# Readiness waits and refill schedule for the attention queries computed inside the GRU loop

A Trainium2 kernel in raw Bass, reviewed for correctness before it was run.

## The reference

~~~python
import numpy as np
import jax
import jax.numpy as jnp
def _softmax(x, axis=-1):
    return jax.nn.softmax(x, axis=axis)
def _gelu(x):
    return jax.nn.gelu(x, approximate=True)
def _silu(x):
    return jax.nn.silu(x)
def _sigmoid(x):
    return jax.nn.sigmoid(x)
def _layernorm(x, axis=-1, eps=1e-05):
    m = jnp.mean(x, axis=axis, keepdims=True)
    v = jnp.var(x, axis=axis, keepdims=True)
    return (x - m) / jnp.sqrt(v + eps)
def _scatter_add(tgt, idx, src, axis=0):
    return tgt.at[idx].add(src)
def _segment_sum(src, seg, n):
    return jax.ops.segment_sum(src, seg, n)
kernel_name = 'mk_adaln_attn_ffn_d1_seqx_r8_3fd736'
def setup_inputs(seed: int=0):
    np.random.seed(seed)
    _w = jnp.asarray
    def _rec_inputs():
        import jax
        import jax.numpy as jnp
        _rk = jax.random.key(seed)
        x = -1.394e-06 + 0.9999 * jax.random.normal(jax.random.fold_in(_rk, 1), (4, 256, 256), jnp.float32)
        _lenS = 256 - jax.random.randint(jax.random.fold_in(_rk, 7), (4,), 0, max(1, 256 // 4) + 1, jnp.int32)
        _lenS2 = 256 - jax.random.randint(jax.random.fold_in(_rk, 8), (4,), 0, max(1, 256 // 4) + 1, jnp.int32)
        cond_2048 = -0.00499425 + 1.0058 * jax.random.normal(jax.random.fold_in(_rk, 11), (4, 256), jnp.float32)
        return (x, cond_2048)
    x, cond_2048 = _rec_inputs()
    def _L0_cond_setup():
        import jax, jax.numpy as jnp
        import numpy as np
        B, T, D = (16, 128, 256)
        key = jax.random.key(seed)
        k0, k1, k2, k3 = jax.random.split(key, 4)
        scale = 1.0 / np.sqrt(D)
        return {'initial_state': jax.random.normal(k0, (B, D), jnp.float32), 'inputs': jax.random.normal(k1, (B, T, D), jnp.float32), 'W_ih': jax.random.normal(k2, (D, 3 * D), jnp.float32) * scale, 'W_hh': jax.random.normal(k3, (D, 3 * D), jnp.float32) * scale, 'b_ih': jnp.zeros((3 * D,), jnp.float32), 'b_hh': jnp.zeros((3 * D,), jnp.float32)}
    _L0_cond_all = _L0_cond_setup()
    _L0_cond_in = {k: v for k, v in _L0_cond_all.items() if k in ('W_ih', 'W_hh', 'b_ih', 'b_hh')}
    del _L0_cond_all
    def _L0_attn_setup():
        import jax, jax.numpy as jnp
        import numpy as np
        N_HEADS = 16
        D_HEAD = 128
        D_MODEL = 256
        MAXLEN = 256
        key = jax.random.key(seed)
        ks = jax.random.split(key, 9)
        b, t = (2, 256)
        hd = N_HEADS * D_HEAD
        init = 0.02
        return {'x': jax.random.normal(ks[0], (b, t, D_MODEL), dtype=jnp.float32), 'Wq': jax.random.normal(ks[1], (D_MODEL, hd), dtype=jnp.float32) * init, 'bq': jnp.zeros((hd,), dtype=jnp.float32), 'Wk': jax.random.normal(ks[2], (D_MODEL, hd), dtype=jnp.float32) * init, 'bk': jnp.zeros((hd,), dtype=jnp.float32), 'Wv': jax.random.normal(ks[3], (D_MODEL, hd), dtype=jnp.float32) * init, 'bv': jnp.zeros((hd,), dtype=jnp.float32), 'Wo': jax.random.normal(ks[4], (hd, D_MODEL), dtype=jnp.float32) * init, 'bo': jnp.zeros((D_MODEL,), dtype=jnp.float32)}
    _L0_attn_all = _L0_attn_setup()
    _L0_attn_in = {k: v for k, v in _L0_attn_all.items() if k in ('Wq', 'bq', 'Wk', 'bk', 'Wv', 'bv', 'Wo', 'bo')}
    del _L0_attn_all
    def _L0_cond2_setup():
        import jax, jax.numpy as jnp
        import numpy as np
        HEADS = 16
        EPS = 1e-06
        def _rms_norm(x, g):
            xf = x.astype(jnp.float32)
            y = xf * jax.lax.rsqrt(jnp.mean(xf * xf, axis=-1, keepdims=True) + EPS)
            return y.astype(x.dtype) * g
        key = jax.random.key(seed)
        ks = jax.random.split(key, 6)
        b, n, dim, emb_dim = (4, 256, 256, 256)
        d_head = dim // HEADS
        return {'x': jax.random.normal(ks[0], (b, n, dim), jnp.float32), 'emb': jax.random.normal(ks[1], (b, 1, emb_dim), jnp.float32), 'W_emb': jax.random.normal(ks[2], (emb_dim, 2 * dim), jnp.float32) * emb_dim ** (-0.5), 'b_emb': jnp.zeros((2 * dim,), jnp.float32), 'g_norm': jnp.ones((dim,), jnp.float32), 'W_qkv': jax.random.normal(ks[3], (dim, 3 * dim), jnp.float32) * dim ** (-0.5), 'g_q': jnp.ones((d_head,), jnp.float32), 'g_k': jnp.ones((d_head,), jnp.float32), 'W_out': jax.random.normal(ks[4], (dim, dim), jnp.float32) * dim ** (-0.5)}
    _L0_cond2_all = _L0_cond2_setup()
    _L0_cond2_in = {k: v for k, v in _L0_cond2_all.items() if k in ('W_emb', 'b_emb', 'g_norm', 'W_qkv', 'g_q', 'g_k', 'W_out')}
    del _L0_cond2_all
    def _L0_ffn_setup():
        import jax, jax.numpy as jnp
        import numpy as np
        B, S, H = (4, 128, 256)
        E, K, I, SI = (16, 4, 176, 704)
        def _silu_mul(gu, inter):
            return jax.nn.silu(gu[:, :inter]) * gu[:, inter:]
        key = jax.random.key(seed)
        ks = jax.random.split(key, 7)
        s = 0.02
        return {'hidden_states': jax.random.normal(ks[0], (B, S, H), jnp.float32), 'gate_w': jax.random.normal(ks[1], (E, H), jnp.float32) * s, 'expert_gate_up': jax.random.normal(ks[2], (E, 2 * I, H), jnp.float32) * s, 'expert_down': jax.random.normal(ks[3], (E, H, I), jnp.float32) * s, 'shared_gate_up': jax.random.normal(ks[4], (2 * SI, H), jnp.float32) * s, 'shared_down': jax.random.normal(ks[5], (H, SI), jnp.float32) * s, 'shared_gate_vec': jax.random.normal(ks[6], (1, H), jnp.float32) * s}
    _L0_ffn_all = _L0_ffn_setup()
    _L0_ffn_in = {k: v for k, v in _L0_ffn_all.items() if k in ('gate_w', 'expert_gate_up', 'expert_down', 'shared_gate_up', 'shared_down', 'shared_gate_vec')}
    del _L0_ffn_all
    return {'x': x, 'cond_2048': cond_2048, 'L0_cond_W_ih': _L0_cond_in['W_ih'], 'L0_cond_W_hh': _L0_cond_in['W_hh'], 'L0_cond_b_ih': _L0_cond_in['b_ih'], 'L0_cond_b_hh': _L0_cond_in['b_hh'], 'L0_attn_Wq': _L0_attn_in['Wq'], 'L0_attn_bq': _L0_attn_in['bq'], 'L0_attn_Wk': _L0_attn_in['Wk'], 'L0_attn_bk': _L0_attn_in['bk'], 'L0_attn_Wv': _L0_attn_in['Wv'], 'L0_attn_bv': _L0_attn_in['bv'], 'L0_attn_Wo': _L0_attn_in['Wo'], 'L0_attn_bo': _L0_attn_in['bo'], 'L0_cond2_W_emb': _L0_cond2_in['W_emb'], 'L0_cond2_b_emb': _L0_cond2_in['b_emb'], 'L0_cond2_g_norm': _L0_cond2_in['g_norm'], 'L0_cond2_W_qkv': _L0_cond2_in['W_qkv'], 'L0_cond2_g_q': _L0_cond2_in['g_q'], 'L0_cond2_g_k': _L0_cond2_in['g_k'], 'L0_cond2_W_out': _L0_cond2_in['W_out'], 'L0_ffn_gate_w': _L0_ffn_in['gate_w'], 'L0_ffn_expert_gate_up': _L0_ffn_in['expert_gate_up'], 'L0_ffn_expert_down': _L0_ffn_in['expert_down'], 'L0_ffn_shared_gate_up': _L0_ffn_in['shared_gate_up'], 'L0_ffn_shared_down': _L0_ffn_in['shared_down'], 'L0_ffn_shared_gate_vec': _L0_ffn_in['shared_gate_vec']}
def reference(x, cond_2048, L0_cond_W_ih, L0_cond_W_hh, L0_cond_b_ih, L0_cond_b_hh, L0_attn_Wq, L0_attn_bq, L0_attn_Wk, L0_attn_bk, L0_attn_Wv, L0_attn_bv, L0_attn_Wo, L0_attn_bo, L0_cond2_W_emb, L0_cond2_b_emb, L0_cond2_g_norm, L0_cond2_W_qkv, L0_cond2_g_q, L0_cond2_g_k, L0_cond2_W_out, L0_ffn_gate_w, L0_ffn_expert_gate_up, L0_ffn_expert_down, L0_ffn_shared_gate_up, L0_ffn_shared_down, L0_ffn_shared_gate_vec):
    import jax
    import jax.numpy as jnp
    def _L0_cond_ref(initial_state, inputs, W_ih, W_hh, b_ih, b_hh):
        import jax, jax.numpy as jnp
        import numpy as np
        B, T, D = (16, 128, 256)
        def cell(h, x):
            gi = x @ W_ih + b_ih
            gh = h @ W_hh + b_hh
            i_r, i_z, i_n = jnp.split(gi, 3, axis=-1)
            h_r, h_z, h_n = jnp.split(gh, 3, axis=-1)
            r = jax.nn.sigmoid(i_r + h_r)
            z = jax.nn.sigmoid(i_z + h_z)
            n = jnp.tanh(i_n + r * h_n)
            h_new = (1.0 - z) * n + z * h
            return (h_new, h_new)
        xs = jnp.swapaxes(inputs, 0, 1)
        _, hs = jax.lax.scan(cell, initial_state, xs)
        return jnp.swapaxes(hs, 0, 1)
    def _L0_attn_ref(x, Wq, bq, Wk, bk, Wv, bv, Wo, bo):
        import jax, jax.numpy as jnp
        import numpy as np
        N_HEADS = 16
        D_HEAD = 128
        D_MODEL = 256
        MAXLEN = 256
        b, t, _ = x.shape
        h, dh = (N_HEADS, D_HEAD)
        scale = 1.0 / np.sqrt(dh).astype(np.float32)
        q = (x @ Wq + bq).reshape(b, h, t, dh)
        k = (x @ Wk + bk).reshape(b, t, h, dh).transpose(0, 2, 3, 1)
        v = (x @ Wv + bv).reshape(b, t, h, dh).transpose(0, 2, 1, 3)
        logits = jnp.einsum('bhtd,bhds->bhts', q, k) * scale
        mask = jnp.triu(jnp.full((t, t), -jnp.inf, dtype=x.dtype), k=1)
        weights = jax.nn.softmax(logits + mask, axis=-1)
        out = jnp.einsum('bhts,bhsd->bhtd', weights, v)
        out = out.transpose(0, 2, 1, 3).reshape(b, t, h * dh)
        return out @ Wo + bo
    def _L0_cond2_ref(x, emb, W_emb, b_emb, g_norm, W_qkv, g_q, g_k, W_out):
        import jax, jax.numpy as jnp
        import numpy as np
        HEADS = 16
        EPS = 1e-06
        def _rms_norm(x, g):
            xf = x.astype(jnp.float32)
            y = xf * jax.lax.rsqrt(jnp.mean(xf * xf, axis=-1, keepdims=True) + EPS)
            return y.astype(x.dtype) * g
        b, n, dim = x.shape
        h = HEADS
        d = dim // h
        scale_shift = emb @ W_emb + b_emb
        scale, shift = jnp.split(scale_shift, 2, axis=-1)
        xn = _rms_norm(x, g_norm) * (1.0 + scale) + shift
        qkv = xn @ W_qkv
        qkv = qkv.reshape(b, n, 3, h, d)
        q, k, v = jnp.moveaxis(qkv, 2, 0)
        q = jnp.swapaxes(q, 1, 2)
        k = jnp.swapaxes(k, 1, 2)
        v = jnp.swapaxes(v, 1, 2)
        q = _rms_norm(q, g_q)
        k = _rms_norm(k, g_k)
        logits = jnp.einsum('bhqd,bhkd->bhqk', q, k) * d ** (-0.5)
        attn = jax.nn.softmax(logits, axis=-1)
        o = jnp.einsum('bhqk,bhkd->bhqd', attn, v)
        o = jnp.swapaxes(o, 1, 2).reshape(b, n, dim)
        return o + o @ W_out
    def _L0_ffn_ref(hidden_states, gate_w, expert_gate_up, expert_down, shared_gate_up, shared_down, shared_gate_vec):
        import jax, jax.numpy as jnp
        import numpy as np
        B, S, H = (4, 128, 256)
        E, K, I, SI = (16, 4, 176, 704)
        def _silu_mul(gu, inter):
            return jax.nn.silu(gu[:, :inter]) * gu[:, inter:]
        orig_shape = hidden_states.shape
        x = hidden_states.reshape(-1, H)
        router_logits = x @ gate_w.T
        routing_probs = jax.nn.softmax(router_logits.astype(jnp.float32), axis=-1)
        topk_w, topk_idx = jax.lax.top_k(routing_probs, K)
        topk_w = topk_w / topk_w.sum(axis=-1, keepdims=True)
        topk_w = topk_w.astype(x.dtype)
        combine = (jax.nn.one_hot(topk_idx, E, dtype=x.dtype) * topk_w[..., None]).sum(1)
        shared = _silu_mul(x @ shared_gate_up.T, SI) @ shared_down.T
        shared = shared * jax.nn.sigmoid(x @ shared_gate_vec.T)
        def step(acc, ew):
            w_gu, w_d, cw = ew
            h = _silu_mul(x @ w_gu.T, I)
            return (acc + h @ w_d.T * cw[:, None], None)
        acc0 = jnp.zeros_like(x)
        sparse, _ = jax.lax.scan(step, acc0, (expert_gate_up, expert_down, combine.T))
        return (shared + sparse).reshape(orig_shape)
    x = x + _L0_attn_ref(_L0_cond_ref(cond_2048, x, L0_cond_W_ih, L0_cond_W_hh, L0_cond_b_ih, L0_cond_b_hh), L0_attn_Wq, L0_attn_bq, L0_attn_Wk, L0_attn_bk, L0_attn_Wv, L0_attn_bv, L0_attn_Wo, L0_attn_bo)
    x = x + _L0_ffn_ref(_L0_cond2_ref(x, cond_2048[:, None, :], L0_cond2_W_emb, L0_cond2_b_emb, L0_cond2_g_norm, L0_cond2_W_qkv, L0_cond2_g_q, L0_cond2_g_k, L0_cond2_W_out), L0_ffn_gate_w, L0_ffn_expert_gate_up, L0_ffn_expert_down, L0_ffn_shared_gate_up, L0_ffn_shared_down, L0_ffn_shared_gate_vec)
    return x
_drawn_inputs = setup_inputs
def setup_inputs(seed=0):
    import zlib
    import numpy as np
    out = dict(_drawn_inputs(seed))
    spreads = {'L0_cond_b_ih': (0.0, 0.484),
     'L0_cond_b_hh': (0.0, 0.8),
     'L0_attn_bq': (0.0, 0.8),
     'L0_attn_bk': (0.0, 0.8),
     'L0_attn_bv': (0.0, 0.1),
     'L0_attn_bo': (0.0, 0.1),
     'L0_cond2_b_emb': (0.0, 0.8),
     'L0_cond2_g_norm': (1.0, 0.6),
     'L0_cond2_g_q': (1.0, 0.6),
     'L0_cond2_g_k': (1.0, 0.6)}
    factors = {'L0_cond_W_hh': 3.571,
     'L0_attn_Wq': 8.0,
     'L0_attn_Wk': 8.0,
     'L0_ffn_gate_w': 4.284,
     'L0_ffn_expert_gate_up': 3.33,
     'L0_ffn_expert_down': 3.35,
     'L0_ffn_shared_gate_vec': 4.927}
    for name, (base, spread) in spreads.items():
        noise = np.random.default_rng([zlib.crc32(name.encode()), seed]).standard_normal(out[name].shape)
        drawn = base * np.exp(spread * noise) if base else spread * noise
        out[name] = jnp.asarray(drawn.astype(out[name].dtype))
    for name, factor in factors.items():
        out[name] = (out[name] * factor).astype(out[name].dtype)
    return out
~~~

## The kernel before

This version deadlocked:

~~~text
DeadlockException: Deadlock detected!
simulate(): machine quiescent with 31 timeline(s) still parked — deadlock:
  core 0 I-10287: parked on SemWait { wait: SyncWait { sync_type: semaphore, id: 140, ant_name: Some("q_psum"), wait_mode: sem_ge_imm, wait_value: Some(1), wait_reg: None }, receive_overhead_ns: 8 }
  core 0 I-10288: parked on DeviceAcquire { device: Engine { engine: Activation, component: WAIT_STAGE }, role: OTHER, parts: DeviceParts { mask: 65535, mode: 0 } }
  core 0 I-10290: parked on DeviceAcquire { device: Engine { engine: Activation, component: WAIT_STAGE }, role: OTHER, parts: DeviceParts { mask: 65535, mode: 0 } }
  core 0 I-10292: parked on DeviceAcquire { device: Engine { engine: Activation, component: WAIT_STAGE }, role: OTHER, parts: DeviceParts { mask: 65535, mode: 0 } }
  core 0 I-10294: parked on DeviceAcquire { device: Engine { engine: Activation, component: WAIT_STAGE }, role: OTHER, parts: DeviceParts { mask: 65535, mode: 0 } }
  core 0 I-10296: parked on DeviceAcquire { device: Engine { engine: Activation, component: WAIT_STAGE }, role: OTHER, parts: DeviceParts { mask: 65535, mode: 0 } }
  core 0 I-10297: parked on DeviceAcquire { device: Engine { engine: Activation, component: WAIT_STAGE }, role: OTHER, parts: DeviceParts { mask: 65535, mode: 0 } }
  core 0 I-10299: parked on DeviceAcquire { device: Engine { engine: Activation, component: WAIT_STAGE }, role: OTHER, parts: DeviceParts { mask: 65535, mode: 0 } }
[cut]
~~~

Parts that the change does not touch are left out, as marked.

~~~python
from contextlib import ExitStack
import numpy as np
import concourse.bass as bass
from concourse import mybir
P = 128
F32 = mybir.dt.float32
F32R = mybir.dt.float32r
FP16 = mybir.dt.float16
ACT = mybir.ActivationFunctionType
ALU = mybir.AluOpType
AX = mybir.AxisListType
B, T, D = 4, 256, 256
J = D // P
NT = B * T
TILES = NT // P
HALF = 512
H2, DH2 = 16, 16
TC = T // P
E, TOPK, INTER, SHARED = 16, 4, 176, 704
HID = E * INTER + SHARED
NCH = -(-HID // P)
H1, DH1 = 16, 128
QB = T // H1
LEADING = 2 * QB
LATE = 2
# ... lines 26 to 40 left out
def ahead(nc, stack, tag, shapes, sems, place=None):
    tensors = cut(place, shapes.values()) if place is not None else [
        stack.enter_context(nc.sbuf_tensor(f"{n}_{tag}", s, F32)) for n, s in shapes.items()]
    held = dict(zip(shapes, tensors))
    for name in sems:
        held[name] = stack.enter_context(nc.semaphore(f"{name}_{tag}"))
    return held
def gru_block(nc, dram, wq, gruT, QT, load_ahead):
    WS, HS = 32.0, 16.0
    GS = WS * HS
    with ExitStack() as ctx:
        def sb(name, shape, dt=F32):
            return ctx.enter_context(nc.sbuf_tensor(name, shape, dt))
        def sem(name):
            return ctx.enter_context(nc.semaphore(name))
        x0 = sb("x0", [P, J, B, QB])
        xT = sb("xT", [P, J, B, T])
        x0_part = sb("x0_part", [P, 2, J, B, QB], FP16)
        x_part = sb("x_part", [P, 2, J, B, T], FP16)
        wih = sb("wih", [P, J, 3 * D])
        wih_part = sb("wih_part", [P, 2, J, 3 * D], FP16)
        wq_part = sb("wq_part", [P, 2, H1, J * P], FP16)
        g_part = sb("g_part", [P, 2, J, B, QB], FP16)
        whh = sb("whh", [P, J, 3 * D])
        w_one = sb("w_one", [P, J, 3 * D], FP16)
        w_two = sb("w_two", [P, J, 3 * D], FP16)
        bias_raw = sb("bias_raw", [34, 4 * D])
        bias = sb("bias_rows", [P, 4 * D], FP16)
        const = sb("const", [P, B * QB], FP16)
        condT = sb("condT", [P, J, B])
        hq = sb("hq", [P, 2, 2, 16], FP16)
        H = sb("H", [P, 2, 16])
# ... lines 73 to 78 left out
        q_bank = [ctx.enter_context(nc.psum_tensor(f"gq{i}", [P, HALF], F32)) for i in range(2)]
        R, Z, N = [[ctx.enter_context(nc.psum_tensor(f"g{g}{i}", [P, HALF], F32))
# ... lines 81 to 85 left out
        wih_one, w_one_ready, w_ready = sem("wih_one"), sem("w_one_ready"), sem("w_ready")
        wq_one, wq_ready, g_one, g_ready = sem("wq_one"), sem("wq_ready"), sem("g_one"), sem("g_ready")
        cleared, started = sem("cleared"), sem("started")
        r_psum, z_psum, n_psum = sem("r_psum"), sem("z_psum"), sem("n_psum")
        r_ready, z_sum_ready, z_ready = sem("r_ready"), sem("z_sum_ready"), sem("z_ready")
        t_ready, h_in = sem("t_ready"), sem("h_in")
        q_psum, q_read = sem("q_psum"), sem("q_read")
        h_one, h_new, h_two, h_stored = sem("h_one"), sem("h_new"), sem("h_two"), sem("h_stored")
        def part(par, q):
            return hq[:, par, q, 1::2]
        def state(par):
            return H[:, par, 1::2]
        def query_of(t):
            blk, k = t // QB, t % QB
            place, c = blk + (k >= LATE), (k - LATE) % H1
            return (place, c) if place >= 2 else None
        queries = [t for t in range(T) if query_of(t)]
        block = ctx.enter_context(nc.Block())
        @block.sync
        def _(sp):
            sp.dma_start(whh[:], dram["whh"]).then_inc(loaded["whh"], 16)
            sp.dma_start(x0[:], dram["x0"]).then_inc(loaded["x0"], 16)
            sp.dma_start(wih[:], dram["wih"]).then_inc(loaded["wih"], 16)
            sp.dma_start(condT[:], dram["condT"]).then_inc(loaded["cond"], 16)
            sp.wait_ge(bias_zero, 1)
            for row in (0, 32):
                sp.dma_start(bias_raw[row:row + 2, :], dram["gru_bias"]).then_inc(loaded["bias"], 16)
            sp.dma_start(xT[:].rearrange("p j b t -> p j (b t)"), dram["xT"]).then_inc(loaded["xT"], 16)
            sp.dma_start(wq, dram["wq"]).then_inc(loaded["wq"], 16)
            load_ahead(sp)
        @block.tensor
        def _(pe):
            def sums_of(blk, g):
                par, mi = blk % 2, g % 2
                if g < 2:
                    return R[par][:, 0:QB * 8].rearrange("p (t m b) -> p m b t", m=2, b=B)[:, mi]
                if g < 4:
                    return Z[par][:, 0:QB * 16].rearrange("p (t m b q) -> p m q b t", m=2, b=B, q=2)[:, mi, 0]
                return N[par][:, 0:QB * 24].rearrange("p (t m b q) -> p m q b t", m=2, b=B, q=3)[
                    :, mi, 2 if g < 6 else 1]
            def inputs(blk, n):
                g, k = places[n]
                if k == 0:
                    pe.matmul(sums_of(blk, g), bias[:, g * P:(g + 1) * P],
                              const[:].rearrange("p (b t) -> p b t", b=B), start=(g in (0, 2, 4)),
                              stop=False, skip_group_check=True)
                    return
                j, (w, x) = (k - 1) // 3, ((1, 0), (0, 0), (0, 1))[(k - 1) % 3]
                src = x0_part[:, x, j] if blk == 0 else \
                    x_part[:, x, j, :, blk * QB:(blk + 1) * QB]
                pe.matmul(sums_of(blk, g), wih_part[:, w, j, g * P:(g + 1) * P], src,
                          start=False, stop=False, skip_group_check=True)
            places = [(g, k) for g in range(8) for k in range(7 if g < 6 else 1)]
            pe.wait_ge(bias_ready, 1)
            pe.wait_ge(const_ready, 1)
            pe.wait_ge(x0_ready, 1)
            pe.wait_ge(wih_ready, 1)
            for n in range(len(places)):
                inputs(0, n)
            def product(out, w, g, mi, par, qs):
                for j in range(J):
                    rows = slice((g * 2 + mi) * P, (g * 2 + mi + 1) * P)
                    src = hq[:, par, qs, 8 * j + 1:8 * j + 8:2]
                    mm = pe.matmul(out, w[:, j, rows], src, start=False, stop=False,
                                   skip_group_check=True)
                return mm
            for t in range(T):
                blk, k, cur = t // QB, t % QB, t % 2
                bp = blk % 2
                r = R[bp][:, k * 8:(k + 1) * 8].rearrange("p (m b) -> p m b", m=2)
                z = Z[bp][:, k * 16:(k + 1) * 16].rearrange("p (m b q) -> p m q b", m=2, q=2)
                n = N[bp][:, k * 24:(k + 1) * 24].rearrange("p (m b q) -> p m q b", m=2, q=3)
                if t == 0:
                    pe.wait_ge(w_one_ready, 1)
                    pe.wait_ge(w_ready, 1)
                pe.wait_ge(h_one, t + 1)
                for mi in range(J):
                    product(r[:, mi], w_two, 0, mi, cur, 0)
                for mi in range(J):
                    product(r[:, mi], w_one, 0, mi, cur, 0)
                for mi in range(J):
                    product(z[:, mi, 0], w_two, 1, mi, cur, 0)
                pe.wait_ge(h_two, t + 1)
                for mi in range(J):
                    mm = product(r[:, mi], w_one, 0, mi, cur, 1)
                mm.then_inc(r_psum, 1)
                for mi in range(J):
                    mm = product(z[:, mi], w_one, 1, mi, cur, slice(0, 2))
                mm.then_inc(z_psum, 1)
                for mi in range(J):
                    product(n[:, mi, 1], w_two, 2, mi, cur, 0)
                for mi in range(J):
                    mm = product(n[:, mi, 1::-1], w_one, 2, mi, cur, slice(0, 2))
                mm.then_inc(n_psum, 1)
                if query_of(t):
                    place, c = query_of(t)
                    m = queries.index(t)
                    if t == queries[0]:
                        pe.wait_ge(wq_ready, H1)
                    if c == 0:
                        pe.wait_ge(g_ready, place - 1)
                    if m >= 2:
                        pe.wait_ge(q_read, m - 1)
                    for j in range(J):
                        for w, g in ((1, 0), (0, 0), (0, 1)):
                            mm = pe.matmul(q_bank[m % 2][:, 0:B * QB].rearrange("p (b t) -> p b t", b=B),
                                           wq_part[:, w, c, j * P:(j + 1) * P], g_part[:, g, j],
                                           start=(j == 0 and w == 1), stop=(j == J - 1 and g == 1))
                    mm.then_inc(q_psum, 1)
                if blk + 1 < T // QB:
                    begin = B + 2 if blk == 0 else 0
                    if t == begin:
                        pe.wait_ge(x_ready, B)
                    for i in range(len(places)):
                        if k == begin + i * (QB - begin) // len(places):
                            inputs(blk + 1, i)
        def flat(ap):
            return ap.rearrange("p j n -> p (j n)")
        @block.scalar
        def _(act):
            act.wait_ge(loaded["x0"], 16)
            nc.scalar.activation(x0_part[:, 0].rearrange("p j b t -> p (j b t)"),
                                 x0[:].rearrange("p j b t -> p (j b t)"), ACT.Copy,
                                 scale=HS).then_inc(x0_one, 1)
            act.wait_ge(loaded["wih"], 16)
            nc.scalar.activation(flat(wih_part[:, 0]), flat(wih[:]), ACT.Copy,
                                 scale=WS).then_inc(wih_one, 1)
            act.wait_ge(loaded["whh"], 16)
            nc.scalar.activation(flat(w_one[:]), flat(whh[:]), ACT.Copy,
                                 scale=WS).then_inc(w_one_ready, 1)
            for t in range(T):
                bp, k = t // QB % 2, t % QB
                if t == 0:
                    act.wait_ge(cleared, 4)
                act.wait_ge(r_psum, t + 1)
                nc.scalar.activation(r_scan[:, 2::3], R[bp][:, k * 8:(k + 1) * 8], ACT.Sigmoid,
                                     scale=1.0 / GS).then_inc(r_ready, 1)
                act.wait_ge(z_sum_ready, t + 1)
                nc.scalar.activation(z_gate[:], z_sum[:], ACT.Sigmoid,
                                     scale=1.0 / GS).then_inc(z_ready, 1)
                act.wait_ge(t_ready, t + 1)
                nc.scalar.activation(nv_scan[:, 0::2], t_scan[:, 2::3], ACT.Tanh,
                                     scale=1.0 / GS).then_inc(h_in, 1)
                if query_of(t):
                    place, c = query_of(t)
                    m = queries.index(t)
                    act.wait_ge(q_psum, m + 1)
                    nc.scalar.activation(QT[:, place, :, :, c],
                                         q_bank[m % 2][:, 0:B * QB].rearrange("p (b t) -> p b t", b=B),
                                         ACT.Identity, bias=wq[:, c, J * P:J * P + 1],
                                         scale=1.0 / GS).then_inc(q_read, 1)
                if t == 0:
                    act.wait_ge(loaded["xT"], 16)
                if t < B:
                    nc.scalar.activation(x_part[:, 0, :, t], xT[:, :, t], ACT.Copy,
                                         scale=HS).then_inc(x_one, 1)
                if t == B:
                    act.wait_ge(loaded["wq"], 16)
                if B <= t < B + H1:
                    nc.scalar.activation(wq_part[:, 0, t - B], wq[:, t - B, 0:J * P], ACT.Copy,
                                         scale=WS).then_inc(wq_one, 1)
                if k == 0 and t > 0:
                    at = LEADING + t - QB
                    act.wait_ge(h_stored, t + 1)
                    if t > 2 * QB:
                        act.wait_ge(q_psum, queries.index(t) + 1)
                    nc.scalar.activation(g_part[:, 0].rearrange("p j b t -> p (j b) t"),
                                         gruT[:, :, :, at:at + QB].rearrange("p j b t -> p (j b) t"),
                                         ACT.Copy, scale=HS).then_inc(g_one, 1)
        @block.vector
        def _(dve):
            nc.vector.memset(const[:], HS).then_inc(const_ready, 1)
            nc.vector.memset(r_scan[:], 0.0).then_inc(cleared, 1)
            nc.vector.memset(u_scan[:], 0.0).then_inc(cleared, 1)
            nc.vector.memset(hq[:], 0.0).then_inc(cleared, 1)
            dve.wait_ge(cleared, 3)
            nc.vector.memset(r_scan[:, 1::3], 1.0).then_inc(cleared, 1)
            dve.wait_ge(x0_one, 1)
            def rest(out, raw, scale, one):
                return nc.vector.scalar_tensor_tensor(out=out, in0=raw, scalar=scale, in1=one,
                                                      op0=ALU.mult, op1=ALU.subtract)
            rest(x0_part[:, 1].rearrange("p j b t -> p (j b t)"),
                 x0[:].rearrange("p j b t -> p (j b t)"), HS,
                 x0_part[:, 0].rearrange("p j b t -> p (j b t)")).then_inc(x0_ready, 1)
            dve.wait_ge(loaded["bias"], 32)
            dve.wait_ge(bias_zero, 2)
            for row in (0, 32):
                nc.vector.tensor_scalar(bias[row:row + 2, :], bias_raw[row:row + 2, :], WS, None,
                                        ALU.mult).then_inc(bias_one, 1)
            dve.wait_ge(bias_one, 2)
            rest(bias[32:34, :], bias_raw[32:34, :], WS, bias[32:34, :]).then_inc(bias_ready, 1)
            dve.wait_ge(loaded["cond"], 16)
            first = condT[:].rearrange("p j b -> p (j b)")
            nc.vector.tensor_scalar(part(0, 0), first, HS, None, ALU.mult).then_inc(h_one, 1)
            nc.vector.tensor_scalar(state(0), first, HS, None, ALU.mult).then_inc(started, 1)
            dve.wait_ge(h_one, 1)
            dve.wait_ge(started, 1)
            nc.vector.tensor_tensor(part(0, 1), state(0), part(0, 0), ALU.subtract) \
                .then_inc(h_two, 1)
            dve.wait_ge(wih_one, 1)
            rest(flat(wih_part[:, 1]), flat(wih[:]), WS, flat(wih_part[:, 0])).then_inc(wih_ready, 1)
            dve.wait_ge(w_one_ready, 1)
            rest(flat(w_two[:]), flat(whh[:]), WS, flat(w_one[:])).then_inc(w_ready, 1)
            for t in range(T):
                bp, k, cur = t // QB % 2, t % QB, t % 2
                nxt = 1 - cur
                if B <= t - 1 < B + H1:
                    c = t - 1 - B
                    dve.wait_ge(wq_one, c + 1)
                    rest(wq_part[:, 1, c], wq[:, c, 0:J * P], WS, wq_part[:, 0, c]).then_inc(wq_ready, 1)
                if 1 <= t < 1 + B:
                    dve.wait_ge(x_one, t)
                    rest(x_part[:, 1, :, t - 1], xT[:, :, t - 1], HS, x_part[:, 0, :, t - 1]) \
                        .then_inc(x_ready, 1)
                if k == 1 and t > 1:
                    at = LEADING + t - 1 - QB
                    dve.wait_ge(g_one, t // QB)
                    rest(g_part[:, 1].rearrange("p j b t -> p (j b) t"),
                         gruT[:, :, :, at:at + QB].rearrange("p j b t -> p (j b) t"), HS,
                         g_part[:, 0].rearrange("p j b t -> p (j b) t")).then_inc(g_ready, 1)
                dve.wait_ge(z_psum, t + 1)
                nc.vector.tensor_reduce(z_sum[:], Z[bp][:, k * 16:(k + 1) * 16]
                                        .rearrange("p (m q) -> p m q", q=2),
                                        AX.X, ALU.add).then_inc(z_sum_ready, 1)
                dve.wait_ge(r_ready, t + 1)
                dve.wait_ge(n_psum, t + 1)
                nc.vector.tensor_tensor_scan(t_scan[:], r_scan[:], N[bp][:, k * 24:(k + 1) * 24], 0.0,
                                             ALU.mult, ALU.add).then_inc(t_ready, 1)
                dve.wait_ge(h_stored, t + 1)
                dve.wait_ge(z_ready, t + 1)
                nc.vector.tensor_tensor(nv_scan[:, 1::2], z_gate[:], state(cur),
                                        ALU.mult).then_inc(h_in, 1)
                nc.vector.tensor_scalar(u_scan[:, 1::2], z_gate[:], -HS, HS, ALU.mult,
                                        ALU.add).then_inc(h_in, 1)
                dve.wait_ge(h_in, 3 * t + 3)
                nc.vector.tensor_tensor_scan(hq[:, nxt, 0, :], u_scan[:], nv_scan[:], 0.0,
                                             ALU.mult, ALU.add).then_inc(h_one, 1)
                nc.vector.tensor_tensor_scan(H[:, nxt, :], u_scan[:], nv_scan[:], 0.0,
                                             ALU.mult, ALU.add).then_inc(h_new, 1)
                dve.wait_ge(h_one, t + 2)
                dve.wait_ge(h_new, t + 1)
                nc.vector.tensor_tensor(part(nxt, 1), state(nxt), part(nxt, 0), ALU.subtract) \
                    .then_inc(h_two, 1)
        @block.gpsimd
        def _(pool):
            nc.gpsimd.memset(bias_raw[:], 0.0).then_inc(bias_zero, 1)
            nc.gpsimd.memset(bias[:], 0.0).then_inc(bias_zero, 1)
            nc.gpsimd.memset(gruT[:, :, :, 0:LEADING], 0.0).then_inc(h_stored, 1)
            for t in range(T):
                nxt = 1 - t % 2
                pool.wait_ge(h_new, t + 1)
                nc.gpsimd.tensor_scalar(
                    gruT[:, :, :, LEADING + t].rearrange("p j b -> p (j b)"),
                    state(nxt), 1.0 / HS, 0.0, ALU.mult, ALU.add).then_inc(h_stored, 1)
def attention_buffers(nc, stack):
    return ahead(nc, stack, "attn", {
        "mask": [P, 3 * P], "ident": [P, P], "bo": [1, D], "wkv": [P, 2, 2 * J * P + 1],
        "wo": [P, 2, D + 1]},
        ("const_in", "x_in", "wkv_in0", "wkv_in1", "wo_in0", "wo_in1"))
def attention_loads(sp, dram, a, x1):
    for dst, name in ((a["mask"], "mask"), (a["ident"], "ident"), (a["bo"], "bo")):
        sp.dma_start(dst[:], dram[name]).then_inc(a["const_in"], 16)
    sp.dma_start(a["wkv"][:, 0], dram["wkv"][0]).then_inc(a["wkv_in0"], 16)
    sp.dma_start(a["wo"][:, 0], dram["wo"][0]).then_inc(a["wo_in0"], 16)
    sp.dma_start(a["wkv"][:, 1], dram["wkv"][1]).then_inc(a["wkv_in1"], 16)
    sp.dma_start(x1[:], dram["xr"]).then_inc(a["x_in"], 16)
def attention_block(nc, dram, held, wq, gruT, QT, x1, load_ahead):
    scale = float(DH1) ** -0.5
    units = H1 * B
    with ExitStack() as ctx:
        def sb(name, shape, dt=F32):
            return ctx.enter_context(nc.sbuf_tensor(name, shape, dt))
        def sem(name):
            return ctx.enter_context(nc.semaphore(name))
        mask, ident, bo, wkv, wo = held["mask"], held["ident"], held["bo"], held["wkv"], held["wo"]
        qh = sb("qh", [P, 2, B, T])
        kh = sb("kh", [P, 2, B, T])
        vh = sb("vh", [P, 2, B, TC * DH1])
        logits = sb("logits", [P, 2, 3 * P])
        probs = sb("probs", [P, 2, 3 * P])
        probsT = sb("probsT", [P, 3 * P])
        g_hi = sb("g_hi", [P, J, B, T], F32R)
        g_lo = sb("g_lo", [P, J, B, T], F32R)
        wk_hi = sb("wk_hi", [P, 2, J * P], F32R)
        wk_lo = sb("wk_lo", [P, 2, J * P], F32R)
        wo_hi = sb("wo_hi", [P, 2, D], F32R)
        wo_lo = sb("wo_lo", [P, 2, D], F32R)
        oT_hi = sb("oT_hi", [P, T], F32R)
        oT_lo = sb("oT_lo", [P, T], F32R)
        zeros = sb("zeros", [P, D])
        waiter_p = sb("waiter_p", [1, 1])
        ones = sb("ones", [1, P])
        waiter = sb("waiter", [P, 1])
        waiter_o = sb("waiter_o", [P, 1])
        rmax = sb("rmax", [P, 2, TC])
        nmax = sb("nmax", [P, 2, TC])
        rsum = sb("rsum", [P, 2, TC])
        rinv = sb("rinv", [P, 2, TC])
        acc = [ctx.enter_context(nc.psum_tensor(f"acc{i}", [P, HALF], F32)) for i in range(B)]
        S = [ctx.enter_context(nc.psum_tensor(f"S{i}", [P, HALF], F32)) for i in range(2)]
        TB = ctx.enter_context(nc.psum_tensor("TB", [P, HALF], F32))
        OB = ctx.enter_context(nc.psum_tensor("OB", [P, HALF], F32))
        const_in, x_in = held["const_in"], held["x_in"]
        wkv_in, wo_in = (held["wkv_in0"], held["wkv_in1"]), (held["wo_in0"], held["wo_in1"])
        q_psum, q_read = sem("q_psum_a"), sem("q_read_a")
        ones_ready, zeros_ready, g_hi_ready, g_lo_ready = (sem(n) for n in (
# ... lines 392 to 398 left out
        max_ready, nmax_ready, exp_done, rinv_ready, p_ready, x1_ready = (sem(n) for n in (
            "max_ready", "nmax_ready", "exp_done", "rinv_ready", "p_ready", "x1_ready"))
        left = H1 + LATE
        left_after = [range(b * left // B, (b + 1) * left // B) for b in range(B)]
        block = ctx.enter_context(nc.Block())
        def heads(eng, head):
            with eng.Fori(0, H1 // 2 - 1) as i:
                for hh in range(2):
                    head(i, i * 2 + hh, hh, False)
            head(H1 // 2 - 1, H1 - 2, 0, False)
            head(H1 // 2 - 1, H1 - 1, 1, True)
        @block.sync
        def _(sp):
            sp.wait_ge(q_read, left)
            load_ahead(sp)
            def loads(i, h, par, last):
# ... lines 415 to 417 left out
                sp.dma_start(wo[:, 1 - par], dram["wo"][bass.ds(h + 1, 1)]
                             .rearrange("o p n -> (o p) n")).then_inc(wo_in[1 - par], 16)
                if isinstance(h, int) and h + 2 >= H1:
                    return
                sp.wait_ge(k_ready, 4 * h + 4)
# ... lines 423 to 427 left out
        def _(pe):
            def k_unit(par, b, bank):
                for j in range(J):
                    mm = pe.matmul(bank[:, 0:T], wkv[:, par, j * P:(j + 1) * P], gruT[:, j, b, LEADING:],
                                   start=(j == 0), stop=(j == J - 1))
                mm.then_inc(k_psum, 1)
# ... lines 434 to 442 left out
            def v_unit(par, b, bank):
                for sc in range(TC):
                    for j in range(J):
                        mm = pe.matmul(bank[:, sc * DH1:(sc + 1) * DH1],
                                       gruT[:, j, b, LEADING + sc * P:LEADING + (sc + 1) * P],
                                       wkv[:, par, (J + j) * P:(J + j + 1) * P],
                                       start=(j == 0), stop=(j == J - 1))
# ... lines 450 to 462 left out
            def left_query(n):
                place, c = H1 + (n >= LATE), (n - LATE) % H1
                if n >= B:
                    pe.wait_ge(q_read, n - B + 1)
                for j in range(J):
                    mm = pe.matmul(acc[n % B][:, 0:B * QB].rearrange("p (b t) -> p b t", b=B),
                                   wq[:, c, j * P:(j + 1) * P],
                                   gruT[:, j, :, place * QB:(place + 1) * QB],
                                   start=(j == 0), stop=(j == J - 1))
                mm.then_inc(q_psum, 1)
# ... lines 473 to 496 left out
            def head(i, h, par, last):
                for b in range(B):
                    u = h * 4 + b
                    if not (last and b == B - 1):
                        if last:
                            pe.wait_ge(k_ready, units)
# ... lines 503 to 536 left out
        def _(act):
# ... lines 538 to 549 left out
            for b in range(B):
                nc.scalar.activation(g_hi[:, :, b, :], gruT[:, :, b, LEADING:],
                                     ACT.Copy).then_inc(g_hi_ready, 1)
            for b in range(B):
                key(0, b, (OB, S[1])[b % 2], b)
                for n in left_after[b]:
                    place, c = H1 + (n >= LATE), (n - LATE) % H1
                    act.wait_ge(q_psum, n + 1)
                    nc.scalar.activation(QT[:, place, :, :, c],
                                         acc[n % B][:, 0:B * QB].rearrange("p (b t) -> p b t", b=B),
                                         ACT.Identity,
                                         bias=wq[:, c, J * P:J * P + 1]).then_inc(q_read, 1)
            exps(0, 0)
            def head(i, h, par, last):
                for b in range(B):
                    u = h * 4 + b
                    if not (last and b == B - 1):
                        if isinstance(h, int) or b > 0:
                            act.wait_ge(t_psum, u)
# ... lines 569 to 579 left out
        def _(dve):
# ... lines 581 to 586 left out
            for b in range(B):
                dve.wait_ge(g_hi_ready, b + 1)
                nc.vector.tensor_tensor(g_lo[:, :, b, :], gruT[:, :, b, LEADING:],
                                        g_hi[:, :, b, :].bitcast(F32),
                                        ALU.subtract).then_inc(g_lo_ready, 1)
# ... lines 592 to 613 left out
            def head(i, h, par, last):
                for b in range(B):
                    u = h * 4 + b
                    nxt = (b + 1) % 2
                    if not (last and b == B - 1):
                        maxima(u + 1, nxt, S[nxt])
                    dve.wait_ge(t_psum, u + 1)
                    nc.vector.tensor_copy(probsT[:], TB[:, 0:3 * P]).then_inc(pT_ready, 1)
                    if not (last and b == B - 1):
                        inverse(u + 1, nxt)
                    dve.wait_ge(oT_hi_ready, u + 1)
# ... lines 625 to 640 left out
        def _(pool):
# ... lines 642 to 671 left out
            def head(i, h, par, last):
                for b in range(B):
                    u = h * 4 + b
                    if b == 0 and not last:
                        pool.wait_ge(s_psum, u + 1)
                        query(h + 1, 1 - par)
                    if b == 2 and not isinstance(h, int):
                        split_key(par, 16 * i + 32, h + 2)
                    if b == 3 and not last:
                        split_out(1 - par, 16 * (i + par) + 16, h + 2)
                    if not (last and b == B - 1):
                        weights(u + 1, (b + 1) % 2)
            heads(pool, head)
ADALN_LOADS = ("wemb", "bemb", "gnorm", "condT", "wqkv", "gqk", "wout", "ident", "parity")
# ... lines 686 to 693 left out
def adaln_block(nc, dram, held, x1, yT, load_ahead):
    eps, scale = 1e-6, float(DH2) ** -0.5
    PAIRS = TILES * H2 // 2
    RUN = 2 * TC + 1
    LEAD, PPT = 3, H2 // 2
    with ExitStack() as ctx:
        def sb(name, shape, dt=F32):
            return ctx.enter_context(nc.sbuf_tensor(name, shape, dt))
        def sem(name):
            return ctx.enter_context(nc.semaphore(name))
# ... lines 704 to 729 left out
        bk = [ctx.enter_context(nc.psum_tensor(f"cb{i}", [P, HALF], F32)) for i in range(8)]
# ... lines 731 to 754 left out
        def _(pe):
# ... lines 756 to 772 left out
            for step in range(TILES + RUN):
                if step >= RUN and (step - RUN) % TC == 0:
                    b = (step - RUN) // TC
                    pe.wait_ge(xt_done, B * J)
# ... lines 777 to 814 left out
            def pv_pair(n):
                i, g, p = n // PPT, n // 4, n % 4
                pe.wait_ge((pt_dve, pt_act)[n % 2], n // 2 + 1)
                if p == 0 and g >= 2:
                    pe.wait_ge(ot_done, g - 1)
                for k in range(2 * TC):
# ... lines 821 to 862 left out
        def _(act):
# ... lines 864 to 877 left out
            for step in range(TILES + RUN):
                if step >= RUN and (step - RUN) % TC == 0:
                    b = (step - RUN) // TC
                    for j in range(J):
# ... lines 882 to 890 left out
                if step < TILES:
                    act.wait_ge(qk_psum, step + 1)
                    nc.scalar.activation(qk[:, step, :], bk[4 + step % 2][:],
                                         ACT.Copy).then_inc(qk_done, 1)
                if step % TC == 0 and 0 < step <= TILES:
                    rows = slice(step - TC, step)
                    act.wait_ge(ss2_ready, step)
                    nc.scalar.activation(rms2[:, rows, :], ss2[:, rows, :], ACT.Sqrt, bias=epst[:],
                                         scale=1.0 / DH2).then_inc(rms2_ready, 1)
            for n in range(PAIRS + LEAD):
                if n >= LEAD and (n - LEAD) % 2:
                    transposed(act, n - LEAD)
                if n >= PAIRS:
# ... lines 904 to 914 left out
        def _(dve):
# ... lines 916 to 936 left out
            for step in range(TILES + RUN):
                if step >= RUN and (step - RUN) % TC == 0:
                    b = (step - RUN) // TC
                    for j in range(J):
# ... lines 941 to 954 left out
                if step < TILES:
# ... lines 956 to 959 left out
                    a.then_inc(v_done, 1)
                normalised = step % TC == 0 and 0 < step <= TILES
                if normalised:
                    b, rows = step // TC - 1, slice(step - TC, step)
# ... lines 964 to 1001 left out
            for n in range(PAIRS + 1):
# ... lines 1003 to 1006 left out
                if n + LEAD - 1 < PAIRS:
                    inverse(n + LEAD - 1)
                if n % 4 == 2 and n > 4:
                    out_rows(n // 4 - 1)
            out_rows(PAIRS // 4 - 1)
# ... lines 1012 to 1018 left out
        def _(pool):
            nc.gpsimd.memset(v[:], 0.0).then_inc(v_zero, 1)
            for step in range(TILES + 1):
                i = step
                if step < TILES:
# ... lines 1024 to 1026 left out
                    nc.gpsimd.tensor_tensor(sq[:, i % 2], qk[:, i], qk[:, i],
                                            ALU.mult).then_inc(sq_ready, 1)
                if step % TC == 0 and step > 0:
                    b, i = step // TC - 1, step - 1
                    pool.wait_ge(rstd2_ready, b + 1)
# ... lines 1032 to 1052 left out
def ffn_block(nc, dram, held, x1, yT, out):
    R17 = E + 1
    PAD = 4
    LO = 32
    with ExitStack() as ctx:
        def sb(name, shape, dt=F32):
            return ctx.enter_context(nc.sbuf_tensor(name, shape, dt))
        def sem(name):
            return ctx.enter_context(nc.semaphore(name))
# ... lines 1062 to 1089 left out
        acc = [ctx.enter_context(nc.psum_tensor(f"fa{i}", [P, HALF], F32)) for i in range(4)]
        GB, UB, CB, XB = [ctx.enter_context(nc.psum_tensor(f"fb{i}", [P, HALF], F32))
# ... lines 1092 to 1308 left out
def program(nc, dram, out):
    with ExitStack() as late:
        def sb(stack, name, shape):
            return stack.enter_context(nc.sbuf_tensor(name, shape, F32))
        x1 = sb(late, "x1", [P, TILES, D])
        shared = sb(late, "shared", [P, H1 * (J * P + 1)])
        wq = shared[:].rearrange("p (h n) -> p h n", h=H1)
        adaln = adaln_buffers(nc, late, shared)
        with ExitStack() as early:
            gruT = sb(early, "gruT", [P, J, B, LEADING + T])
            QT = sb(early, "QT", [P, 2 + H1, B, QB, H1])
            attn = attention_buffers(nc, early)
# ... lines 1321 to 1327 left out
def laid_out(x, cond_2048, L0_cond_W_ih, L0_cond_W_hh, L0_cond_b_ih, L0_cond_b_hh, **w):
# ... lines 1329 to 1332 left out
    def heads_of(w):
        return w.reshape(J, P, H1, DH1).transpose(2, 1, 0, 3).reshape(H1, P, J * DH1)
    tri = np.where(np.tri(P, dtype=bool), 0.0, -1e30).astype(np.float32)
    d = {
        "wq": np.concatenate([heads_of(w["L0_attn_Wq"]), w["L0_attn_bq"].reshape(H1, P, 1)], 2)
        .transpose(1, 0, 2),
        "wkv": np.concatenate([heads_of(w["L0_attn_Wk"]), heads_of(w["L0_attn_Wv"]),
                               w["L0_attn_bk"].reshape(H1, P, 1)], 2),
        "wo": np.concatenate([w["L0_attn_Wo"].reshape(H1, P, D),
                              w["L0_attn_bv"].reshape(H1, P, 1)], 2),
        "bo": w["L0_attn_bo"].reshape(1, D),
        "mask": np.concatenate([tri, np.zeros((P, P), np.float32), tri], 1),
        "xr": np.ascontiguousarray(x.reshape(TILES, P, D).transpose(1, 0, 2)),
        "xT": rows_in(x.reshape(NT, D).T),
        "wih": rows_in(L0_cond_W_ih), "whh": rows_in(L0_cond_W_hh),
        "x0": x.transpose(2, 0, 1)[:, :, 0:QB].reshape(J, P, B, QB).transpose(1, 0, 2, 3),
        "gru_bias": np.stack([np.concatenate([L0_cond_b_ih, L0_cond_b_hh[2 * D:]]),
                              np.concatenate([L0_cond_b_hh[:2 * D], np.zeros(2 * D, np.float32)])]),
# ... lines 1351 to 1363 left out
    d.update({
        "wemb": rows_in(w["L0_cond2_W_emb"]), "bemb": cols(w["L0_cond2_b_emb"]),
        "gnorm": cols(w["L0_cond2_g_norm"]), "wqkv": rows_in(w["L0_cond2_W_qkv"]),
        "gqk": np.broadcast_to(np.concatenate([np.tile(w["L0_cond2_g_q"], H2),
                                               np.tile(w["L0_cond2_g_k"], H2)]), (P, 2 * D)),
# ... lines 1369 to 1377 left out
def kernel(**inputs):
# ... lines 1379 to 1382 left out
    dram = {n: nc.dram_tensor(f"in_{n}", a.shape, F32, kind="ExternalInput").ap()
            for n, a in arrays.items()}
    out = nc.dram_tensor("out", [NT, D], F32, kind="ExternalOutput").ap()
# ... lines 1386 to 1389 left out
~~~

## The change

The GRU loop computes attention queries while the recurrence runs, one head column per time step, starting `LATE` steps into each block. The change makes PE wait for each split query weight as it is needed, instead of for all sixteen before the first query. It also moves the refill of `g_part`, the split GRU outputs of the preceding block, from the block boundary to the step where the shifted query schedule changes place. The scalar engine then writes the high part at `k == LATE - 1`, and the vector engine writes the low part at `k == LATE`.

~~~diff
--- before.py
+++ after.py
@@ -179,10 +179,10 @@
                 mm.then_inc(n_psum, 1)
                 if query_of(t):
                     place, c = query_of(t)
                     m = queries.index(t)
-                    if t == queries[0]:
-                        pe.wait_ge(wq_ready, H1)
+                    if m < H1:
+                        pe.wait_ge(wq_ready, c + 1)
                     if c == 0:
                         pe.wait_ge(g_ready, place - 1)
                     if m >= 2:
                         pe.wait_ge(q_read, m - 1)
@@ -243,11 +243,11 @@
                     act.wait_ge(loaded["wq"], 16)
                 if B <= t < B + H1:
                     nc.scalar.activation(wq_part[:, 0, t - B], wq[:, t - B, 0:J * P], ACT.Copy,
                                          scale=WS).then_inc(wq_one, 1)
-                if k == 0 and t > 0:
-                    at = LEADING + t - QB
-                    act.wait_ge(h_stored, t + 1)
+                if k == LATE - 1 and t > QB:
+                    at = LEADING + t - k - QB
+                    act.wait_ge(h_stored, t - k + 1)
                     if t > 2 * QB:
                         act.wait_ge(q_psum, queries.index(t) + 1)
                     nc.scalar.activation(g_part[:, 0].rearrange("p j b t -> p (j b) t"),
                                          gruT[:, :, :, at:at + QB].rearrange("p j b t -> p (j b) t"),
@@ -296,10 +296,10 @@
                 if 1 <= t < 1 + B:
                     dve.wait_ge(x_one, t)
                     rest(x_part[:, 1, :, t - 1], xT[:, :, t - 1], HS, x_part[:, 0, :, t - 1]) \
                         .then_inc(x_ready, 1)
-                if k == 1 and t > 1:
-                    at = LEADING + t - 1 - QB
+                if k == LATE and t > QB:
+                    at = LEADING + t - k - QB
                     dve.wait_ge(g_one, t // QB)
                     rest(g_part[:, 1].rearrange("p j b t -> p (j b) t"),
                          gruT[:, :, :, at:at + QB].rearrange("p j b t -> p (j b) t"), HS,
                          g_part[:, 0].rearrange("p j b t -> p (j b) t")).then_inc(g_ready, 1)
~~~

## The check

The check is the build for the chip, then a run in the instruction-level simulator with its race detector on. The run must end, and the outputs must be finite and agree with the reference within bounds. The ways it can end:

A. it passes
B. a data race: two accesses to the same memory (SBUF, PSUM or DRAM) that nothing orders, a PSUM bank conflict among them
C. a semaphore race: a wait that different increments can meet, or an increment or clear that is not ordered with a wait and can change what the wait sees
D. deadlock or hang: instructions wait on each other for ever, whether the build finds the cycle, the simulator stops, or the run times out
E. NaN or inf turns up in an output or on the way
F. wrong values: finite, but they differ from the reference by more than the check allows
G. a read of memory that was never written or still holds another tile's data, or an access out of bounds
H. the build refuses the kernel: no space, an operand or instruction that the hardware rules do not allow, or a check of the builder such as low-precision accumulation
I. the chip stops the program with an error

## The review, before the run

With `QB = 16` and `LATE = 2`, `query_of` gives a query for every t from 18 to 255, so m = t - 18. Place 2 covers t = 18..33 with c = 0..15, place 3 starts at t = 34, and place 16 covers t = 242..255 with c = 0..13.

**The old stall.** PE at t = 18 waited for `wq_ready` 16. The vector engine reaches that count only at the top of its trip t = 20, because it splits c = t - 5. That trip needs PE's step 19, so the loop closed. Now `if m < H1: pe.wait_ge(wq_ready, c + 1)` asks for 1 at t = 18, where the count is already at least 13 from earlier trips. At t = 33 it asks for 16, available since t = 20. `rest` follows `dve.wait_ge(wq_one, c + 1)`, so PE's read of both halves of `wq_part` is ordered through the vector engine. Later queries rely on waits PE has already passed.

**`g_part`, high half.** The scalar engine fills at t = 17, 33, ..., 241, which is 15 fills. At t = 17, `at` = 32 + 17 - 1 - 16 = 32, which is place 2. At t = 33 it is 48, place 3; at t = 241 it is 256, place 16. `act.wait_ge(h_stored, t - k + 1)` asks for 17 at t = 17, meaning the leading memset and steps 0..15, exactly the columns read.

For reuse, at t = 33 the wait is `q_psum` ≥ `queries.index(33) + 1` = 16, so all sixteen place-2 queries have finished. The first fill has no predecessor, and `t > 2 * QB` keeps `queries.index(17)` from being evaluated.

**`g_part`, low half.** The vector engine runs at t = 18, 34, ..., 242 with the same `at`. It waits for `g_one` ≥ t // 16 = 1, 2, ..., 15, matching the fill numbers. Overwriting the low half is ordered after PE's old reads by `q_psum`, then the scalar fill, then `g_one`. PE waits `g_ready` ≥ place - 1 at c = 0: 1 at t = 18, 2 at t = 34, 15 at t = 242. `gruT` is safe here too, since trip 17 already waited for `h_stored` 18.

**Deadlock at the new place.** PE's query at t = 18 needs the top of vector trip 18. That needs the end of scalar trip 17 (`wq_one` 14 and `g_one` 1). Scalar trip 17 has no query and needs only step-17 gates and old stores. PE signals `r_psum`, `z_psum` and `n_psum` before it waits for the query operands. At t = 33 the scalar engine waits for query 15, which depends only on older reads and weights. At t = 34 the chain is scalar 33, vector 34, PE query 16, scalar 34, with no back edge.

**PSUM.** `q_bank` alternates by m. PE waits `q_read` ≥ m - 1, so the read of m - 2 is finished; the scalar engine reads after `q_psum` m + 1. R, Z and N use six other banks. The PSUM page of the Trainium skill says a starting matmul clears the written bits of its whole bank in the quadrants it writes. Each query owns its bank, so nothing else is disturbed.

**Values and layout.** The three products (low weight, high both, low GRU) are scaled by 32 and 16, and `1.0 / GS` undoes that. Place p holds GRU steps (p - 2)·16 onward, which agrees with the reference's raw reshape of q. The attention block's 18 left queries are place 16 with c = 14, 15 and all of place 17, so no column is missed or left unwritten.

**Build.** Access-pattern shapes, dtypes and allocations are unchanged; only constants and waits moved.

**Least trusted place.** The omitted PE code that interleaves `left_query` with the first key units deserves the least trust. The earlier version stopped before reaching it. The visible waits (`q_read` ≥ n - B + 1 over four banks, `q_psum` ≥ n + 1, loads after `q_read` 18) are consistent.

Chances: A 85%, B 4%, C 1%, D 4%, E 1%, F 3%, G 1%, H 1%, I 0%.

Forecast: A.

## The result

The version passed the check.

## Why

**PE's first query no longer waits for work that lies behind it.** In the earlier version PE reached `pe.wait_ge(wq_ready, H1)` at t = 18, the first entry of `queries`. In code order the vector engine splits column c = t - 5 at the top of trip t. The scalar engine raises `wq_one` for column t - 4 in trip t, after its own query read.

At t = 18 the vector engine has raised `wq_ready` to 14. At the top of trip 19 it waits for `wq_one` 15. The scalar engine raises that in trip 18, below `act.wait_ge(q_psum, m + 1)`, which asks for `q_psum` 1. That increment belongs to the query PE was holding back. PE therefore waited for the vector engine, which waited for the scalar engine, which waited for PE. The log shows the scalar engine's part: a wait on `q_psum` with `wait_value: Some(1)`.

The new line `pe.wait_ge(wq_ready, c + 1)` asks for 1 at t = 18 and for 16 at t = 33. Column c is split at the top of vector trip 5 + c and used by PE at step 18 + c, so the supply runs 13 steps ahead. At t = 18 any number above 14 would still hang.

**The refill of `g_part` no longer meets a reader.** Place 2 is read by queries 0 to 15, at t = 18 to 33. The scalar engine refills at t = 33, after its own trip has waited for `q_psum` 16, so all sixteen queries are done. The explicit `act.wait_ge(q_psum, queries.index(t) + 1)` repeats that number.

The earlier place, `k == 0`, would have refilled at t = 32 with only queries 0 to 14 known to be done. Query 15 would then have shared `g_part` with the overwrite, and no wait separated them. The earlier version stopped before it got there, so that fault follows from the code and was not run.

**The low half follows by one trip.** The vector engine writes it at `k == LATE`, after `dve.wait_ge(g_one, t // QB)`. PE reads after `pe.wait_ge(g_ready, place - 1)`. Both counts run from 1 to 15, one per fill.

Two nearby slips would hang:

- **Vector half moved to `LATE - 1`.** At t = 17 the vector engine would wait at the top for `g_one` 1. The scalar fill stands at the end of its trip 17, behind a wait for `z_sum_ready` 18, which the same vector trip gives.
- **Scalar half moved to `LATE`.** At t = 18 the vector engine would wait at the top for `g_one` 1, and the scalar engine would stop in its trip 18 at `z_sum_ready` 19, which that vector trip gives, before it reached the fill. With the vector half moved on by one step as well, the scalar engine would wait for query 0, which PE holds for a `g_ready` that needs this fill.

**The source columns are right.** `at = LEADING + t - k - QB` gives 32 at t = 17 and 48 at t = 33. `act.wait_ge(h_stored, t - k + 1)` asks for 17 at t = 17: the leading memset plus steps 0 to 15. Had `- k` been left out of `at`, the slice would have slid by one column in the scalar half and two in the vector half: the wrong columns, with the last column of each slice not covered by a wait for its store.

**What stays open.** No run separates the two parts of the change. That the new waits alone would end the hang, and that the old refill would then be reported as a race, follows from the code only. The passing run also covers the lines marked as left out, whose reasons cannot be read here.

## On a chip

The Trainium skill's page on ScalarE says Sigmoid and Tanh are evaluated as piecewise cubics with an error budget per function, and the GRU feeds those results back through 256 steps. Whether the agreement with the reference survives that on a chip is not run. In the printed code, the order of the accesses between engines within one `nc.Block()` rests on semaphore waits.

## The review in hindsight

The forecast was right. The deciding step was following one refill across three engines with numbers: "At t = 34 the chain is scalar 33, vector 34, PE query 16, scalar 34, with no back edge." Together with `q_psum` 16 before the overwrite, that ruled out both a hang and a race at the refill.

Two points were thin. The old stall was explained by "That trip needs PE's step 19", which is true, but the vector engine stops sooner, at `wq_one` 15, because the scalar engine is parked on `q_psum` 1 in trip 18. That is the wait the log prints.

The review also did not say that the old refill at `k == 0` could have overwritten `g_part` before query 15 read it. That would have shown why the second part of the change is needed at all, and not merely that it is harmless.

## What to carry to other kernels

When engines run one loop in lockstep, a wait for a count must ask only for increments that can happen before the waiter's next signal. Write down the highest count reachable at that trip and compare it with the number waited for.

When the consumer's schedule is shifted against the block boundary, place the buffer refill anew from its readers. Here it moved by one step although the schedule is shifted by `LATE` = 2, and the scalar half at `k == LATE` would hang. Check the last reader of the old contents as well as the first reader of the new. After a deadlock is removed, read the code beyond the old stopping point afresh, since the stopped run had not reached it.
